# A change to a kernel

A Trainium2 kernel in raw Bass. Each change is traced through the code before it is run; then its result is given, and at the end why.

## The inputs

The reference program's inputs, by name, type and shape:

~~~text
x: float32 [3125, 256]
src: int32 [100000]
dst: int32 [100000]
edge_weight: float32 [100000]
L0_gnn_W: float32 [2, 256, 256]
L0_gnn_attn_l: float32 [2, 256]
L0_gnn_attn_r: float32 [2, 256]
L0_gnn_bias: float32 [2, 256]
L0_ffn_Wg: float32 [256, 8]
L0_ffn_bg: float32 [8]
L0_ffn_W1: float32 [8, 256, 512]
L0_ffn_b1: float32 [8, 512]
L0_ffn_W2: float32 [8, 512, 256]
L0_ffn_b2: float32 [8, 256]
L1_ffn_W_gat: float32 [256, 16]
L1_ffn_att_src: float32 [4, 4]
L1_ffn_att_dst: float32 [4, 4]
L1_ffn_b_gat: float32 [16]
L1_ffn_ln_gamma: float32 [16]
L1_ffn_ln_beta: float32 [16]
L1_ffn_W1: float32 [4, 256, 512]
L1_ffn_b1: float32 [4, 512]
L1_ffn_W2: float32 [4, 512, 256]
L1_ffn_b2: float32 [4, 256]
L1_ffn_edge_index: int32 [2, 65536]
L2_gnn_W_nb: float32 [256, 256]
L2_gnn_b_nb: float32 [256]
L2_gnn_W_self: float32 [256, 256]
L2_gnn_b_self: float32 [256]
L2_ffn_router_w1: float32 [256, 128]
L2_ffn_router_b1: float32 [128]
L2_ffn_router_w2: float32 [128, 6]
L2_ffn_router_b2: float32 [6]
L2_ffn_expert_w1: float32 [6, 256, 256]
L2_ffn_expert_b1: float32 [6, 256]
L2_ffn_expert_w2: float32 [6, 256, 256]
L2_ffn_expert_b2: float32 [6, 256]
L2_ffn_expert_w3: float32 [6, 256, 256]
L2_ffn_expert_b3: float32 [6, 256]
L3_gnn_W: float32 [256, 8, 32]
L3_gnn_att_src: float32 [8, 32]
L3_gnn_att_dst: float32 [8, 32]
L3_gnn_bias: float32 [256]
L3_ffn_router_w: float32 [8, 256]
L3_ffn_w1: float32 [8, 256, 256]
L3_ffn_b1: float32 [8, 256]
L3_ffn_w2: float32 [8, 256, 256]
L3_ffn_b2: float32 [8, 256]
~~~

## The kernel

This version passes the check below. Parts that the changes do not touch are left out, as marked.

~~~python
from contextlib import ExitStack, contextmanager
import concourse.bass as bass
from concourse import mybir
ALU = mybir.AluOpType
ACT = mybir.ActivationFunctionType
F32 = mybir.dt.float32
I32 = mybir.dt.int32
BF16 = mybir.dt.bfloat16
U32 = mybir.dt.uint32
AX = mybir.AxisListType.X
P = 128
D = 256
# ... lines 13 to 36 left out
    def sb(self, name, shape, dt=F32):
        return self.stack.enter_context(self.nc.sbuf_tensor(f"{self.name}_{name}", shape, dt))
    def sem(self, name):
        s = self.nc.alloc_semaphore(f"{self.name}_{name}")
        self.sems.append(s)
        return s
# ... lines 43 to 53 left out
        sb = lambda n, shape: stack.enter_context(nc.sbuf_tensor(f"{name}_{n}", shape, F32))
# ... lines 55 to 65 left out
class Chain:
    def __init__(self, eng, sem):
        self.eng, self.sem, self.n = eng, sem, 0
# ... lines 69 to 77 left out
    def restart(self):
        self.eng.sem_clear(self.sem)
# ... lines 80 to 83 left out
class Graph:
# ... lines 85 to 103 left out
    def allot(self, st, NT):
        sb = lambda n, shape, dt=F32: st.sb(f"{self.tag}_{n}", shape, dt)
        sem = lambda n: st.sem(f"{self.tag}_{n}")
# ... lines 107 to 122 left out
        self.last, self.ends = sb("last", [1, 2, NT]), sb("ends", [1, NT])
# ... lines 124 to 135 left out
def build_graphs(nc, c, m, g, weight, weights_main, wide_row, setting, x):
# ... lines 137 to 143 left out
    first, second = (nc.dram_tensor(f"main_{n}", (P * F + HALO, 2), I32, kind="Internal").ap() for n in ("first", "second"))
    ranks = nc.dram_tensor("gate_ranks", (P * NT, 1), I32, kind="Internal").ap()
    with stage(nc, "graphs") as st:
        sb, sem = st.sb, st.sem
# ... lines 148 to 217 left out
        with nc.Block() as block:
# ... lines 219 to 304 left out
            def _(dve):
# ... lines 306 to 553 left out
                def fill(s):
                    ch, row, held, scan, left, dest, spare, chunk_f = s.ch, s.row, s.held, s.scan, s.left, s.dest, s.spare, s.chunk_f
                    past, raw, last = s.past, s.raw, s.last
# ... lines 557 to 560 left out
                    with dve.Fori(0, n) as k:
# ... lines 562 to 564 left out
                        ch.add(dve.tensor_scalar(last[:, 0, :], left[:, :], 1.0, float(WIDE), ALU.max, ALU.min))
# ... lines 566 to 568 left out
                        ch.add(dve.tensor_tensor(last[:, 1, :], dest[:, :], last[:, 0, :], ALU.add))
                        ch.add(dve.tensor_scalar(row[:, 0:NT], last[:, 0, :], float(width), None, ALU.is_ge))
                        ch.join()
                        ch.add(dve.scalar_tensor_tensor(last[:, 1, :], last[:, 1, :], -float(width * (c.NT + 1)), s.ends[:, :], ALU.add, ALU.mult))
                        for u in range(2, s.whole_row + 1):
                            ch(dve.scalar_tensor_tensor(row[:, 0:NT], last[:, 0, :], float(u * width), row[:, 0:NT], ALU.is_ge, ALU.add))
                        ch.join()
                        ch.add(dve.tensor_tensor(last[:, 1, :], last[:, 1, :], spare[:, :], ALU.add))
# ... lines 577 to 579 left out
                        ch.add(dve.tensor_scalar(last[:, 1, :], last[:, 1, :], float(width * c.NT), None, ALU.add))
# ... lines 581 to 590 left out
                        ch.add(dve.tensor_copy(s.last_i[:, :, :], last[:, :, :]))
# ... lines 592 to 761 left out
    H = attend[0] if attend else 0
# ... lines 763 to 770 left out
        sb, sem = st.sb, st.sem
# ... lines 772 to 1046 left out
        sb, sem = st.sb, st.sem
# ... lines 1048 to 1293 left out
def attend_dense(nc, c, name, counts, rows, own_rows, out, clear, per_tile):
    RW = D + 2
    HI, G, Q = c.NT, 2, 5
    QH, W = HI // Q, G * P
# ... lines 1298 to 1303 left out
    with stage(nc, name) as st:
        sb, sem = st.sb, st.sem
# ... lines 1306 to 1328 left out
        lowered, scaled, factored, faded, finished = (sem(n) for n in ("lowered", "scaled", "factored", "faded", "finished"))
# ... lines 1330 to 1346 left out
        with nc.Block() as block:
# ... lines 1348 to 1379 left out
            def _(act):
# ... lines 1381 to 1411 left out
                def fades(b, g):
                    when(act, c, lowered, b * NG + g + 1)
                    act.activation(fade[:, :, :], fade[:, :, :], ACT.Exp).then_inc(scaled, 1)
                def older(b, g, size):
# ... lines 1416 to 1419 left out
                def group(b, g, first=False, last=False):
# ... lines 1421 to 1427 left out
                    if not first:
                        older(b, g - 1, G)
                with act.Fori(0, bands) as b:
# ... lines 1431 to 1442 left out
                    group(b, NG - 1, last=True)
                    fades(b, NG - 1)
                    older(b, NG - 1, LAST)
            @block.tensor
            def _(pe):
# ... lines 1448 to 1469 left out
                def group(b, g, last=False):
                    size = LAST if last else G
# ... lines 1472 to 1476 left out
                with pe.Fori(0, bands) as b:
# ... lines 1478 to 1481 left out
                    group(b, NG - 1, last=True)
            @block.vector
            def _(dve):
# ... lines 1485 to 1581 left out
                def factor(b, g, size):
                    n = b * NG + g
                    mine = bass.ds(g * G, size)
                    when(dve, c, scaled, n + 1)
# ... lines 1586 to 1637 left out
def attend_features(nc, c, name, counts, base_row, rows, own, neighbours, ends, out, state):
    HI, G, Q = c.NT, 2, 5
    QH, W = HI // Q, G * P
# ... lines 1641 to 1645 left out
    with stage(nc, name) as st:
        sb, sem = st.sb, st.sem
# ... lines 1648 to 1670 left out
        seen_in, lowered, scaled, finished, stored = (sem(n) for n in ("seen_in", "lowered", "scaled", "finished", "stored"))
# ... lines 1672 to 1682 left out
        def groups(eng, b, body, first=0):
# ... lines 1684 to 1688 left out
        with nc.Block() as block:
            @block.sync
            def _(sp):
                def rows_back(q):
                    last = min((q + 1) * QH, whole)
                    for k, target in enumerate((score_rows, feature_rows)):
                        sp.dma_start(target[:, q * QH:last, :],
                                     rows[q * QH * P:last * P, k * D:(k + 1) * D].rearrange("(t p) w -> p t w", p=P)).then_inc(rows_in[q], 16)
                        if last < (q + 1) * QH:
# ... lines 1698 to 1735 left out
            def _(act):
# ... lines 1737 to 1740 left out
                with act.Fori(0, bands) as b:
# ... lines 1742 to 1773 left out
                    def group(b, g, n):
# ... lines 1775 to 1780 left out
                        act.activation(scale[:, 0:n, :], scale[:, 0:n, :], ACT.Exp).then_inc(scaled, 1)
# ... lines 1782 to 1831 left out
            def _(dve):
# ... lines 1833 to 1879 left out
                with dve.Fori(0, bands) as b:
# ... lines 1881 to 1910 left out
                    def finish(b, g, n):
# ... lines 1912 to 1927 left out
                        when(dve, c, scaled, b * NG + g + 1)
# ... lines 1929 to 1936 left out
                        ch.join()
                        ch.add(dve.tensor_scalar(h, den, 0.0, None, ALU.is_gt))
                        ch(dve.tensor_scalar(new_den, den, 1e-37, None, ALU.max))
                        ch(dve.reciprocal(new_den, new_den))
                        ch.add(dve.tensor_tensor(agg, new_num, new_den, ALU.mult))
                        ch(dve.tensor_scalar(s, h, -1.0, 1.0, ALU.mult, ALU.add))
                        ch(dve.tensor_tensor(new_num, s, own_x, ALU.mult))
                        ch(dve.tensor_tensor(agg, agg, new_num, ALU.add))
                        ch.add(dve.tensor_tensor(x, x, agg, ALU.add))
                        ch(dve.tensor_scalar(h, h, -0.5, -2.0 * FLOOR, ALU.add, ALU.mult))
                        ch(dve.tensor_tensor(peak, t, h, ALU.min))
                        dve.sem_inc(finished, 1)
                    groups(dve, b, finish)
                    ch.restart()
                    ch(dve.tensor_scalar(level[:, :], level[:, :], 1.0, None, ALU.add))
                    ch(dve.tensor_tensor(turnover[:, :], level[:, :], levels[:, :], ALU.is_ge))
                    ch.add(dve.scalar_tensor_tensor(upper[:, :], turnover[:, :], -SPAN, upper[:, :], ALU.mult, ALU.add))
                    ch.add(dve.scalar_tensor_tensor(lower[:, :], turnover[:, :], -SPAN, lower[:, :], ALU.mult, ALU.add))
                    ch(dve.tensor_scalar(turnover[:, :], turnover[:, :], -1.0, 1.0, ALU.mult, ALU.add))
                    ch(dve.tensor_tensor(level[:, :], level[:, :], turnover[:, :], ALU.mult))
                    ch(dve.tensor_scalar(cut[:, 0:1], level[:, :], float(EXACT), float(EXACT), ALU.mult, ALU.add))
                ch.restart()
class Stream:
    def __init__(self, c, table, base_row, fewest):
        self.fewest = fewest
        self.base_row, self.columns = base_row, table.shape[1]
        self.table, self.NT = table, c.NT
    def total(self, eng):
        return eng.value_load(self.base_row[0:1, self.NT:self.NT + 1], min_val=1, max_val=self.columns - 4 * WIDE)
    def rounds(self, total, ring):
        return (total + ring * SLOTS) // (ring * SLOTS)
    def octet(self, o):
        return self.table[:, bass.ds(o * SLOTS, SLOTS)]
    def bounds(self, eng, t):
        begins = eng.value_load(self.base_row[0:1, bass.ds(t, 1)], min_val=0, max_val=self.columns - 4 * WIDE)
        ends = eng.value_load(self.base_row[0:1, bass.ds(t + 1, 1)], min_val=self.fewest, max_val=self.columns - 4 * WIDE)
        return begins, ends
def fill_masks(dve, ch, c, masks):
    row = c.iota[:, 0:SLOTS].unsqueeze(2).broadcast_to([P, SLOTS, SLOTS])
    slot = c.iota[:, 0:SLOTS].unsqueeze(1).broadcast_to([P, SLOTS, SLOTS])
    ch.add(dve.tensor_tensor(masks[:, 0, :, :], slot, row, ALU.is_lt))
    ch.add(dve.tensor_tensor(masks[:, 1, :, :], slot, row, ALU.is_ge))
    ch.add(dve.memset(masks[:, 2, :, :], 0.0))
    ch.join()
    ch(dve.tensor_scalar(masks[:, 0:2, :, :], masks[:, 0:2, :, :], FLOOR, None, ALU.mult))
def mask_of(masks, row, H):
    return masks[:, :, :, :].rearrange("p k r j -> p (k r j)")[:, bass.ds(row * SLOTS, SLOTS)].unsqueeze(2).broadcast_to([P, SLOTS, H])
def closing_row(ends, o):
    return SLOTS + ends % SLOTS + (ends // SLOTS - o + 65535) // 65536 * SLOTS
def attend_heads_beside_experts(nc, c, name, table, base_row, rows, H, bias, tiny, router, w_in, b_in, w_out, b_out, out):
    DH = D // H
    VW = H * (DH + 1)
    RW = D + H
    E, HT = w_in.shape[0], w_in.shape[2] // P
    G, ADDED = 4, SLOTS // 2
    SIZES = (1,) + (G,) * ((c.NT - 1) // G)
    FIRST = [sum(SIZES[:g]) for g in range(len(SIZES))]
    stream = Stream(c, table, base_row, FEWEST_MAIN)
    assert HT == 2 and E == 2 * G and sum(SIZES) == c.NT
    with stage(nc, name) as st:
        sb, sem = st.sb, st.sem
        idx = sb("idx", [P, RING_MAIN, SLOTS], I32)
        got = sb("got", [P, RING_MAIN * SLOTS * RW])
        e, d = sb("e", [P, SLOTS + 1, H]), sb("d", [P, SLOTS + 1, H])
        rows_v = sb("v", [P, 2, SLOTS + 1, H, DH + 1])
        masks, nobody = sb("masks", [P, 3, SLOTS, SLOTS]), sb("nobody", [1, RW])
        top, rden = sb("top", [P, H]), sb("rden", [P, H])
        flat = sb("flat", [P, D])
        bias_all = sb("bias", [P, D])
        w1, w2, wr = sb("w1", [P, E, KT, HT * P]), sb("w2", [P, E, HT, D]), sb("wr", [P, KT, E])
        b1, b2 = sb("b1", [P, E, HT]), sb("b2", [E, D])
        g_now, g_turned = sb("g_now", [P, G, E]), sb("g_turned", [E, G, P])
        h = sb("h", [P, 2, HT, G * P])
        stats, moments, rstd, xn = sb("stats", [P, G, 6]), sb("moments", [P, G, 2]), sb("rstd", [P, G]), sb("xn", [P, G, D])
        xt = sb("xt", [P, G, KT, P])
        s, t1, oh1, oh2 = (sb(n, [P, G, E]) for n in ("s", "t1", "oh1", "oh2"))
        m1, m2, i1, u, z, g1, g2 = (sb(n, [P, G]) for n in ("m1", "m2", "i1", "u", "z", "g1", "g2"))
        warmed, warm = sb("warmed", [P, 1]), sem("warm")
        chain_sem, loaded, weights_in, arrived = (sem(n) for n in ("chain", "loaded", "weights_in", "arrived"))
        idx_in = [sem(f"idx_in_{a}") for a in range(RING_MAIN)]
        gathered = [sem(f"got_{a}") for a in range(RING_MAIN)]
        shifted, exped, released, freed, valued, summed = (sem(n) for n in ("shifted", "exped", "released", "freed", "valued", "summed"))
        blank, blank_in = sem("blank"), sem("blank_in")
        older, aged, scaled = sb("older", [P, 2, H]), sem("aged"), sem("scaled")
        varied, rooted, normed, flipped, turned = (sem(n) for n in ("varied", "rooted", "normed", "flipped", "turned"))
        scored, gate_shifted, gate_exped, gated = (sem(n) for n in ("scored", "gate_shifted", "gate_exped", "gated"))
        g_flipped, g_copied, biased, bias_added = (sem(n) for n in ("g_flipped", "g_copied", "biased", "bias_added"))
        product, hidden, used, added, stored = (sem(n) for n in ("product", "hidden", "used", "added", "stored"))
        ps = c.psum
        p = ps[:, 7, 0:(SLOTS + 1) * H].rearrange("p (s h) -> p s h", h=H)
        logits = ps[:, 4, 0:G * E].rearrange("p (t e) -> p t e", e=E)
        n_loads = 3 + KT + E
        def tiles(eng, tile, step):
            def attend(t, *halves):
                begins, ends = stream.bounds(eng, t)
                tile(t, begins, ends, lambda half: steps(halves[half]))
            def steps(listed):
                for k, g, size in listed:
                    step(k, g, size)
            def pair(place, g, size, before):
                return ([(place + 2 * G, g - 1, before)] if before and place < 4 else []) + [(place, g, size)]
            attend(0, [], [])
            for j in range(G):
                attend(1 + j, pair(2 * j, 0, 1, 0), pair(2 * j + 1, 0, 1, 0))
            for j in range(G):
                attend(1 + G + j, pair(2 * j, 1, G, 1), pair(2 * j + 1, 1, G, 1))
            last = len(SIZES) - 1
            with eng.Fori(3, last + 1) as i:
                for j in range(G):
                    attend((i - 1) * G + (j + 1), pair(2 * j, i - 1, G, G), pair(2 * j + 1, i - 1, G, G))
            for k in range(4):
                steps([(8 + k, last - 1, G), (k, last, G)])
            steps([(k, last, G) for k in range(4, 12)])
        first_of = lambda g, size: 0 if size == 1 else (g - 1) * G + 1
        buffer = lambda o: got[:, bass.ds((o % RING_MAIN) * (SLOTS * RW), SLOTS * RW)].rearrange("p (s w) -> p s w", w=RW)
        weighed_rows = lambda o: rows_v[:, bass.ds(o % 2, 1), :, :, :].rearrange("p o s h d -> p (o s) h d")
        totals = lambda o: ps[:, bass.ds(5 + o % 2, 1), 0:VW].rearrange("p o n -> p (o n)")
        older_of = lambda o: older[:, bass.ds(o % 2, 1), :].rearrange("p o h -> p (o h)")
        halves_of = lambda size: [(q, min(2, size - 2 * q)) for q in range(-(-size // 2))]
        halves_before = lambda g, size: 0 if size == 1 else g * 2 - 1
        with nc.Block() as block:
            @block.sync
            def _(sp):
                rounds = stream.rounds(stream.total(sp), RING_MAIN)
                def load(o, a):
                    sp.dma_start(idx[:, a, :], stream.octet(o)).then_inc(idx_in[a], 16)
                for a in range(RING_MAIN):
                    load(a, a)
                sp.wait_ge(blank, 2)
                sp.dma_start(rows[c.N:c.N + 1, :], nobody[:, :]).then_inc(blank_in, 16)
                sp.dma_start(bias_all[:, :], bias.rearrange("(o n) -> o n", o=1).broadcast_to([P, D])).then_inc(loaded, 16)
                with nc.allow_non_contiguous_dma(reason="biases, one column per block"):
                    sp.dma_start(w1[:, :, :, :], w_in.rearrange("e (k p) n -> p e k n", p=P)).then_inc(weights_in, 16)
                    sp.dma_start(w2[:, :, :, :], w_out.rearrange("e (k p) n -> p e k n", p=P)).then_inc(weights_in, 16)
                    for k in range(KT):
                        sp.dma_start(wr[:, k, :], router[:, k, :]).then_inc(weights_in, 16)
                    for x in range(E):
                        sp.dma_start(b1[:, x, :], b_in[x, :].rearrange("(k p) -> p k", p=P)).then_inc(weights_in, 16)
                    sp.dma_start(b2[:, :], b_out).then_inc(weights_in, 16)
                with sp.Fori(0, rounds) as q:
                    for a in range(RING_MAIN):
                        when(sp, c, gathered[a], (q + 1) * (16 * SLOTS))
                        sp.sem_inc(arrived, 1)
                        load(q * RING_MAIN + (RING_MAIN + a), a)
                for a in range(RING_MAIN):
                    when(sp, c, idx_in[a], rounds * 16 + 16)
            @block.gpsimd
            def _(pool):
                rounds = stream.rounds(stream.total(pool), RING_MAIN)
                last_node, last_row = pool.to_reg(c.N - 1), pool.to_reg(c.N)
                pool.wait_ge(blank_in, 16)
                with pool.Fori(0, rounds) as q:
                    for a in range(RING_MAIN):
                        when(pool, c, idx_in[a], (q + 1) * 16)
                        when(pool, c, freed, q * RING_MAIN + (a + 1))
                        for k in range(SLOTS):
                            at = (a * SLOTS + k) * RW
                            pool.indirect_dma_start(
                                out=got[:, at:at + RW], out_offset=None, in_=rows[:, :],
                                in_offset=bass.IndirectOffsetOnAxis(ap=idx[:, a, k:k + 1].bitcast(U32), axis=0),
                                bounds_check=last_row, oob_is_err=False).then_inc(gathered[a], 16)
                for g, size in enumerate(SIZES):
                    pool.wait_ge(added, 1 + (g + 1) * E)
                    for t in range(FIRST[g], FIRST[g] + size):
                        pool.indirect_dma_start(
                            out=out[:, :], out_offset=bass.IndirectOffsetOnAxis(ap=c.node[:, t:t + 1].bitcast(U32), axis=0),
                            in_=c.x[:, t * D:(t + 1) * D], in_offset=None, bounds_check=last_node, oob_is_err=False).then_inc(stored, 16)
                pool.wait_ge(stored, 16 * c.NT)
            @block.scalar
            def _(act):
                act.wait_ge(warm, 1)
                act.activation(warmed[:, :], warmed[:, :], ACT.Exp)
                act.sem_inc(hidden, HT)
                act.wait_ge(weights_in, 16 * n_loads)
                def weights(o):
                    act.wait_ge(shifted, 1)
                    act.sem_clear(shifted)
                    act.activation(older_of(o), d[:, SLOTS, :], ACT.Exp).then_inc(aged, 1)
# ... lines 2115 to 2123 stand in the diff
                                             ACT.Copy, scale=older_of(o)[:, k:k + 1])
                    ins.then_inc(scaled, 1)
# ... lines 2126 to 2139 stand in the diff
                    for m in range(HT):
                        when(act, c, product, turn * HT + (m + 1))
                        act.activation(h[:, x % 2, m, 0:size * P], ps[:, m, 0:size * P], ACT.Gelu,
                                       bias=b1[:, x, m:m + 1]).then_inc(hidden, 1)
                def step(k, g, size):
                    if k == 0:
                        when(act, c, varied, g + 1)
                        act.activation(rstd[:, 0:size], rstd[:, 0:size], ACT.Sqrt).then_inc(rooted, 1)
                    if k == 2:
                        for q, n in halves_of(size):
                            when(act, c, flipped, halves_before(g, size) + (q + 1))
                            act.activation(xt[:, 2 * q:2 * q + n, :, :].rearrange("p u k n -> p (u k n)"), ps[:, 4, 0:n * D], ACT.Copy).then_inc(turned, 1)
                    if k == 3:
                        when(act, c, gate_shifted, g + 1)
                        act.activation(t1[:, 0:size, :], t1[:, 0:size, :], ACT.Exp).then_inc(gate_exped, 1)
                    if k == 5:
                        when(act, c, g_flipped, g + 1)
                        act.activation(g_turned[:, 0:size, :].rearrange("e t n -> e (t n)"), ps[0:E, 4, 0:size * P], ACT.Copy).then_inc(g_copied, 1)
                    if 3 <= k < 3 + E:
                        gelus(g * E + (k - 3), k - 3, size)
                tiles(act, tile, step)
            @block.tensor
            def _(pe):
                pe.sem_inc(used, 2)
                pe.sem_inc(summed, 2)
                pe.wait_ge(weights_in, 16 * n_loads)
                def sums(t, o, opening):
                    when(pe, c, valued, o + t + 1)
                    rows_now = weighed_rows(o)
                    for k in range(ADDED):
                        ins = pe.matmul(totals(o), c.ident[:, :], rows_now[:, k, :, :].rearrange("p h d -> p (h d)"),
                                        start=(k == 0), stop=opening and k == ADDED - 1)
                    if not opening:
                        when(pe, c, scaled, o)
                        ins = pe.matmul(totals(o), c.ident[:, :], rows_now[:, SLOTS, :, :].rearrange("p h d -> p (h d)"),
                                        start=False, stop=True)
                    ins.then_inc(summed, 1)
                def tile(t, begins, ends, at):
                    sums(t, begins // SLOTS, True)
                    at(0)
                    with pe.Fori(begins // SLOTS + 1, ends // SLOTS + 1) as o:
                        sums(t, o, False)
                    at(1)
                def transposes(g, size, q):
                    if q == 0:
                        when(pe, c, normed, g + 1)
                        when(pe, c, bias_added, halves_before(g, size) + 1)
                    else:
                        when(pe, c, turned, halves_before(g, size) + q)
                    for j in range(2 * q, min(2 * q + 2, size)):
                        for k in range(KT):
                            ins = pe.transpose(ps[:, 4, (j % 2) * D + k * P:(j % 2) * D + (k + 1) * P],
                                               xn[:, j, k * P:(k + 1) * P], c.ident[:, :])
                    ins.then_inc(flipped, 1)
                def scores(g, size):
                    when(pe, c, turned, halves_before(g, size) + len(halves_of(size)))
                    for j in range(size):
                        for k in range(KT):
                            ins = pe.matmul(logits[:, j, :], xt[:, j, k, :], wr[:, k, :], start=(k == 0), stop=(k == KT - 1))
                    ins.then_inc(scored, 1)
                def products(turn, x, size):
                    for m in range(HT):
                        when(pe, c, hidden, turn * HT + (m + 1))
                        for k in range(KT):
                            ins = pe.matmul(ps[:, m, 0:size * P], w1[:, x, k, m * P:(m + 1) * P], xt[:, 0:size, k, :],
                                            start=(k == 0), stop=(k == KT - 1))
                        ins.then_inc(product, 1)
                def outputs(turn, x, size):
                    when(pe, c, added, turn + 1)
                    when(pe, c, hidden, turn * HT + 2 * HT)
                    for j in range(size):
                        for m in range(HT):
                            ins = pe.matmul(ps[:, 2 + j // 2, (j % 2) * D:(j % 2 + 1) * D], h[:, x % 2, m, j * P:(j + 1) * P],
                                            w2[:, x, m, :], start=(m == 0), stop=(m == HT - 1))
                    ins.then_inc(used, 1)
                def gates_turned(g, size):
                    when(pe, c, gated, g + 1)
                    for j in range(size):
                        ins = pe.transpose(ps[0:E, 4, j * P:(j + 1) * P], g_now[:, j, :], c.ident[:, :])
                    ins.then_inc(g_flipped, 1)
# ... lines 2220 to 2246 left out
            def _(dve):
# ... lines 2248 to 2260 left out
                def scores_of(t, o, row, opening):
# ... lines 2262 to 2268 left out
                    if not opening:
                        dve.wait_ge(exped, 1)
                        dve.sem_clear(exped)
# ... lines 2272 to 2274 left out
                def values_of(t, o, closing, shared=False):
                    rows_now = weighed_rows(o)
                    if closing is not None:
                        dve.wait_ge(exped, closing)
                        dve.sem_clear(exped)
# ... lines 2280 to 2290 left out
                def tile(t, begins, ends, at):
                    ch.restart()
                    ch(dve.memset(e[:, SLOTS, :], START))
                    first, last = begins // SLOTS, ends // SLOTS
# ... lines 2295 to 2299 left out
                    with dve.Fori(first + 2, last) as o:
# ... lines 2301 to 2304 left out
                    scores_of(t, last, SLOTS + ends % SLOTS, False)
                    values_of(t, last - 1, None)
                    ch.restart()
                    values_of(t, last, 1, shared=True)
                    ch.restart()
                    at(1)
                    when(dve, c, summed, last + t + 3)
                    sums_now = by_head(totals(last))
# ... lines 2313 to 2402 left out
def attend_beside_experts(nc, c, name, table, base_row, rows, own_rows, bias, tiny, place, agg, ahead, y, state):
    H, DH = 4, 4
# ... lines 2405 to 2415 left out
    with stage(nc, name) as st:
        sb, sem = st.sb, st.sem
# ... lines 2418 to 2450 left out
        with nc.Block() as block:
# ... lines 2452 to 2523 left out
            def _(act):
# ... lines 2525 to 2533 left out
                def attend_tile(t, at):
                    def exponentials(o):
                        act.wait_ge(shifted, 1)
                        act.sem_clear(shifted)
# ... lines 2538 to 2570 left out
            def _(dve):
# ... lines 2572 to 2628 left out
                def tile(t, beside):
# ... lines 2630 to 2635 left out
                    def scores_of(o, row, opening):
# ... lines 2637 to 2641 left out
                        if not opening:
                            dve.wait_ge(exped, 1)
                            dve.sem_clear(exped)
# ... lines 2645 to 2647 left out
                    def values_of(o, closing):
                        if closing:
                            dve.wait_ge(exped, 1)
                            dve.sem_clear(exped)
                        mine, older = weights(o, 0, SLOTS), weights(o, SLOTS, SLOTS + 1).rearrange("p s h -> p (s h)")
# ... lines 2653 to 2655 left out
                        ch.add(dve.tensor_tensor(by_head(acc), by_head(acc), spread(older), ALU.mult))
# ... lines 2657 to 2659 left out
                        ch.add(dve.tensor_tensor(older, older, den, ALU.mult))
# ... lines 2661 to 2666 left out
                    first, last = begins // SLOTS, ends // SLOTS
                    scores_of(first, begins % SLOTS, True)
                    beside()
                    with dve.Fori(first + 1, last + 1) as o:
# ... lines 2671 to 2674 left out
                    values_of(last, True)
# ... lines 2676 to 2691 left out
        sb, sem = st.sb, st.sem
# ... lines 2693 to 2725 left out
class WeightRows:
    def __init__(self, st, c, setting, t, room=ENTRY):
        sb = st.sb
# ... lines 2729 to 2737 left out
        self.last = setting.entries.shape[0] - 1
        self.chunks = setting.entries.shape[0] // SLOTS + 1
    def fetch(self, pool):
        n = pool.value_load(self.set.wide_row[0:1, 0:1], min_val=1, max_val=self.chunks)
        last_entry = pool.to_reg(self.last)
# ... lines 2743 to 2760 left out
    def next_rows(self, dve, ch, b):
        c, t, none, keep, hi = self.c, self.t, self.none, self.keep, self.hi
        src = self.src[:, 0:ENTRY]
        ch(dve.tensor_scalar(self.at[:, :], self.at[:, :], float(self.last), None, ALU.min))
# ... lines 2765 to 2811 left out
        sb, sem = st.sb, st.sem
# ... lines 2813 to 2907 left out
def route_experts(nc, c, name, E, two_softmax, func, layers, routed, done, setting=None):
# ... lines 2909 to 2921 left out
    with stage(nc, name) as st:
        sb, sem = st.sb, st.sem
# ... lines 2924 to 2944 left out
        marked, scaled, joined, pointed, finished = (sem(n) for n in ("marked", "scaled", "joined", "pointed", "finished"))
# ... lines 2946 to 2968 left out
        with nc.Block() as block:
# ... lines 2970 to 3013 left out
            def _(act):
# ... lines 3015 to 3017 left out
                for k in range(PARTS):
# ... lines 3019 to 3021 left out
                    act.activation(worth[:, k % 2, :, 1, :], at_hi[:, k % 2, :, :], ACT.Copy, scale=c.ids[:, 0:1]).then_inc(scaled, 1)
# ... lines 3023 to 3040 left out
            def _(pe):
# ... lines 3042 to 3044 left out
                for k in range(PARTS):
                    pe.wait_ge(marked, k + 1)
                    pe.wait_ge(scaled, k + 1)
# ... lines 3048 to 3223 left out
def gnn_transformer_kernel(nc, a, out):
# ... lines 3225 to 3231 left out
    with ExitStack() as ctx:
        def sb(name, shape, dt=F32):
            return ctx.enter_context(nc.sbuf_tensor(name, shape, dt))
# ... lines 3235 to 3240 left out
        c.ident, c.before, c.ones = sb("ident", [P, P]), sb("before", [P, P]), sb("ones", [P, P])
# ... lines 3242 to 3249 left out
        c.first = sb("first", [P, 2, 2])
# ... lines 3251 to 3314 left out
        with nc.sbuf_tensor("l2_ends", [P, 2, D], F32) as ends:
# ... lines 3316 to 3344 left out
~~~

## The check

Each version is built for the chip and then run in the instruction-level simulator with its race detector on. The run must end, and the outputs must be finite and agree with the reference within bounds. A version can fail by a data race, a semaphore race, a deadlock, NaN or inf, wrong values, a read of memory that it has not written, or a refusal by the build. The simulator fills memory that was never written with NaN and refuses most reads of bytes that still belong to an earlier tile.

## Change 1, to the kernel above

~~~diff
--- before.py
+++ after.py
@@ -2115,9 +2115,9 @@
                     act.wait_ge(released, 1)
                     act.sem_clear(released)
                     act.activation(p, d[:, :, :], ACT.Exp).then_inc(exped, 1)
-                def older_totals(t, o):
                     act.wait_ge(aged, 1)
                     act.sem_clear(aged)
+                def older_totals(t, o):
                     when(act, c, summed, o + t + 2)
                     for k in range(H):
                         ins = act.activation(weighed_rows(o)[:, SLOTS, k, :], totals(o - 1)[:, k * (DH + 1):(k + 1) * (DH + 1)],
@@ -2126,14 +2126,12 @@
                 def tile(t, begins, ends, at):
                     first, last = begins // SLOTS, ends // SLOTS
                     weights(first)
-                    act.wait_ge(aged, 1)
-                    act.sem_clear(aged)
                     weights(first + 1)
                     at(0)
-                    older_totals(t, first + 1)
                     with act.Fori(first + 2, last + 1) as o:
                         weights(o)
-                        older_totals(t, o)
+                        older_totals(t, o - 1)
+                    older_totals(t, last)
                     at(1)
                 def gelus(turn, x, size):
                     when(act, c, used, turn + 1)
~~~

### Trace

1. The hunks, in order.
   - Hunk 1 moves `act.wait_ge(aged, 1)` and `act.sem_clear(aged)` from the head of `older_totals` to the tail of `weights`.
   - Hunk 2 drops the separate aged wait after `weights(first)`. The loop now runs `older_totals(t, o - 1)`, and `older_totals(t, last)` follows it. Touched: `older` (two slots), slot `SLOTS` of `rows_v`, PSUM banks 5 and 6, `aged`, `scaled`, `summed`.

2. Does every `weights` have exactly one aged wait? `older_of(o)` is written with `.then_inc(aged, 1)`, then `p`, then wait and clear. The removed pair after `weights(first)` is replaced by the one inside `weights`. `aged` goes 0, 1, 0 each call, and Scalar alone raises, awaits and clears it in the printed lines. The next increment is issued after the clear, so no second increment can meet the same wait.

3. Which octets get totals? Take first=10, last=14.
   - Before: 11, then 12, 13, 14.
   - Now: trip o=12 does `weights(12)`, totals 11; o=13 does totals 12; o=14 does totals 13; the tail does totals 14.
   - With last=13 the loop does 11 and 12 and the tail does 13.

   Order and count agree, so `scaled` still equals o after the totals of o, as PE's `when(pe, c, scaled, o)` needs.

4. Is `older_of(o)` complete when its scale operand is read? The Trainium skill's VectorE page warns that a ScalarE accumulator output used as the next op's scale is read stale without a semaphore. Totals 11 read slot 1, whose write was awaited on `aged` inside `weights(11)`; totals 14 read slot 0, awaited in `weights(14)`. Closed by the moved wait.

5. Is a slot of `older` overwritten too early? `weights(12)` writes slot 0 and `weights(13)` slot 1; totals 11, read from slot 1, stand between them. `weights(14)` writes slot 0 after totals 12. Two slots just suffice.
   - Earlier, totals 13 waited for sums 12, hence for `scaled` 12, before `weights(14)`. That proof of completion is now absent, leaving a write after a read on Scalar's own queue.
   - The skill's PSUM page gives ScalarE a strict FIFO queue. The printed DVE lines carry the same kind of hazard: two `ch.add` reads of `turnover`, then a `ch` that writes it. `restart` clears straight away, which suggests `ch` joins after issuing. An older reader ahead in a FIFO is therefore not expected to be reported.

6. Are the totals safe between PE and Scalar? `older_totals(t, 12)` waits `summed` at 14+t. PE starts at 2 and sums(t,11) brings 11+t+3=14+t, so bank 6 (11%2=1) is finished. PE's sums 13 write bank 6 again, but PE must first finish sums 12, which wait `scaled` 12, set by the last activation reading bank 6. Meanwhile sums 12 write bank 5. No collision. Writing slot `SLOTS` of buffer 12%2 needs sums 10 done, and sums 11 done implies it.

7. Can the later totals close a cycle? `weights(14)` waits `shifted` from scores 14 and `released` from the reading of p for octet 13. The body of DVE's loop and of `values_of` is left out; its tail shows scores last, values last-1, values last. Buffer reuse by values 13 requires sums 11, which require `scaled` 11. Scalar has already done totals 11 and 12 before `weights(14)`. Values 14 require sums 12, again already scaled. No cycle, with one octet of margin.

8. Did DVE lean on Scalar's old order? Formerly `exped` for 14 came after totals 13 had awaited sums 12, which guarded buffer 0 for values 14. Now totals 12 await only sums 11 before that `exped`. A wait of DVE's own is needed, in lines left out. The printed evidence favours one: `pe.sem_inc(summed, 2)` gives credit for two buffers, which Scalar's waits at o+t+2 with o of at least 1 would not need, and `values_of` takes `t`. This stays a residual risk.

9. Side work and tile ends. `at(0)` still stands before the first totals and `at(1)` after the last. DVE's `when(dve, c, summed, last + t + 3)` waits for sums last, hence totals last, before the next tile reuses the same slot. `shifted` is cleared before `exped` is raised, as earlier. `totals(o - 2)` with o at least 2 stays non-negative.

10. Weighing: the shift by one octet looks consistently made, and no certain fault was found. The riskiest new access is `weights(o)` writing the `older` slot that totals o-2 read, closed by Scalar's FIFO order with `older_totals(t, o - 1)` of the previous trip ahead of it. The lesser doubt is DVE's unseen wait on `summed`. The forecast is a pass.

Verdict before the run: it passes the check (chance of passing: 86 in 100).

### Result

The version failed with a data race.

~~~text
RaceCondition: Single-core race (core 0)
WRITE(l3a_older) without proper synchronization with prior op READ(l3a_older) which is Activation instruction #2299, but this WRITE is only synchronized with Activation instructions through #2298.
Prior Instruction I-29109 : ACT Activation out=[dt.float32@l3a_v_set:R[Activation_tmp_29107][[4752, 128], [1, 33]]] in=[dt.float32@ps_set:R[Activation_tmp_29089][[4096, 128], [1, 33]], 0, dt.float32@l3a_older_set:R[Activation_tmp_29099][[16, 128], [1, 1]], 0] func=ActivationFunctionType.Copy 
Current Instruction I-29069 : ACT Activation out=[dt.float32@l3a_older_set:R[Activation_tmp_29067][[16, 128], [1, 8]]] in=[dt.float32@l3a_d_set+64:[[72, 128], [1, 8]], 0, 1, 0] func=ActivationFunctionType.Exp  update:S[l3a_aged]++1
~~~

## Trying a fix

Step 5 named this write after read on `older` and wrongly let queue order close it. The WRITE, I-29069, is the Exp in `weights(o)`. The READ, #2299 (I-29109), is a Copy of `older_totals(t, o - 2)`, which uses the same slot. Synchronisation reaches only #2298, likely the Exp into `p`, through `exped` and `shifted`. Formerly totals o-1 preceded `weights(o)` and awaited sums o-2, hence `scaled` o-2. Calling `older_totals(t, o - 1)` after `weights(o)` removed that proof. With two slots, a repair must prove the copies complete before the next trip's write. `scaled` already counts them, so awaiting it needs neither a further slot nor the old order. Tile boundaries are covered by DVE's wait on `summed`.

~~~diff
--- before.py
+++ after.py
@@ -2132,4 +2132,5 @@
                         weights(o)
                         older_totals(t, o - 1)
+                        when(act, c, scaled, o - 1)
                     older_totals(t, last)
                     at(1)
~~~

After totals o-1, `scaled` equals o-1, so the new wait covers all their copies before `weights(o + 1)` writes that slot. Its increment is already issued, so no cycle arises, and later increments follow the wait in Scalar's order. No space or count changes. The remaining risk is step 8: values o may lack DVE's own wait for sums o-2, which the first race could have hidden. The credit of two on `summed` makes such a wait likely. Chance of passing: 84 in 100.

The patched version passed the check.

The run confirms that one wait on `scaled` removes the race and that no other fault showed; the patched version was not run on a chip. It cures the fault with a real completion wait on the slot's last readers, and keeps the one-octet shift. The try guessed at left-out lines for #2298's path and for DVE's wait before values o.

## Why change 1 failed

The rule that decides is that a Scalar write after a Scalar read needs proof of completion, which place in the queue is not. It comes from the message. The Trainium skill's PSUM page calls ScalarE's queue strict FIFO, but the same-engine hazards measured on the VectorE page are reads after writes. Whether the failing order does harm on a chip is not settled and was not run.

The trace in hindsight. Step 5 went wrong. It named the exact pair and wrote that "That proof of completion is now absent", then closed it with "An older reader ahead in a FIFO is therefore not expected to be reported". Queue order was taken for completion order. The `turnover` lines on Vector were taken to show what the checker would accept on Scalar. "Two slots just suffice" was false for the changed lines; with the wait on `scaled` of the patched version, two slots do suffice.

The printed waits showed the gap: `when(act, c, summed, o + t + 2)` in `older_totals` and `when(pe, c, scaled, o)` in `sums`. Before `weights(14)`, totals 12 reach back only to sums 11 and `scaled` 11, while slot 0 was last read under `scaled` 12.

Step 10 repeated the error by ranking this access as riskiest and naming FIFO order as its closing argument. The counts in step 3 for first=10, last=14 and in step 6 hold. Step 8's doubt about `exped` was not a second fault in the simulator, since the patched version keeps that order and passes.

To carry over. When a stage is delayed by one loop trip, recount for each ring buffer which reader the remaining semaphore waits prove complete before its slot is rewritten, readers on the writer's own engine included. Here the ring needed proof back to octet o-2, and the waits gave only o-3.
